# A change to a kernel

A Trainium2 kernel in Tile for eight cores. Each change is traced through the code before it is run; then its result is given, and at the end why.

## The reference

~~~python
import numpy as np
import jax
import jax.numpy as jnp
def _softmax(x, axis=-1):
    return jax.nn.softmax(x, axis=axis)
def _gelu(x):
    return jax.nn.gelu(x, approximate=True)
def _silu(x):
    return jax.nn.silu(x)
def _sigmoid(x):
    return jax.nn.sigmoid(x)
def _layernorm(x, axis=-1, eps=1e-05):
    m = jnp.mean(x, axis=axis, keepdims=True)
    v = jnp.var(x, axis=axis, keepdims=True)
    return (x - m) / jnp.sqrt(v + eps)
def _scatter_add(tgt, idx, src, axis=0):
    return tgt.at[idx].add(src)
def _segment_sum(src, seg, n):
    return jax.ops.segment_sum(src, seg, n)
kernel_name = 'mk_xattn_seq_d1_seqx_r4_28c815'
def setup_float32(seed: int=0):
    np.random.seed(seed)
    _w = jnp.asarray
    def _rec_inputs():
        import jax
        import jax.numpy as jnp
        _rk = jax.random.key(0)
        x = -0.0002928 + 1 * jax.random.normal(jax.random.fold_in(_rk, 1), (128, 128, 256), jnp.float32)
        _lenS = 128 - jax.random.randint(jax.random.fold_in(_rk, 7), (128,), 0, max(1, 128 // 4) + 1, jnp.int32)
        _lenS2 = 128 - jax.random.randint(jax.random.fold_in(_rk, 8), (128,), 0, max(1, 128 // 4) + 1, jnp.int32)
        _ctx_1024P = jax.random.normal(jax.random.fold_in(_rk, 11), (128, 16, 256), jnp.float32)
        _ctx_1024c = jax.random.dirichlet(jax.random.fold_in(_rk, 511), 0.3 * jnp.ones((16,), jnp.float32), (128, 128))
        _ctx_1024t = jnp.einsum('bsk,bkd->bsd', _ctx_1024c, _ctx_1024P)
        _ctx_1024t = _ctx_1024t * jax.lax.rsqrt(jnp.mean(jnp.square(_ctx_1024t)) + 1e-12) * 0.953939
        ctx_1024 = -1.39393e-06 + 0.999914 * (_ctx_1024t + 0.3 * jax.random.normal(jax.random.fold_in(_rk, 611), (128, 128, 256), jnp.float32))
        return (x, ctx_1024)
    x, ctx_1024 = _rec_inputs()
    def _L0_xattn_setup():
        import jax, jax.numpy as jnp
        import numpy as np
        D_MODEL = 256
        N_HEADS = 16
        D_K = D_MODEL // N_HEADS
        D_FF = 1024
        B, S = (2, 512)
        LN_EPS = 1e-05
        NEG_INF = -1e+30
        def layer_norm(x, g, b):
            mu = jnp.mean(x, axis=-1, keepdims=True)
            var = jnp.mean(jnp.square(x - mu), axis=-1, keepdims=True)
            return (x - mu) * jax.lax.rsqrt(var + LN_EPS) * g + b
        key = jax.random.key(0)
        ks = jax.random.split(key, 16)
        sd = 0.02
        inp = {'query': jax.random.normal(ks[0], (B, S, D_MODEL), jnp.float32), 'key': jax.random.normal(ks[1], (B, S, D_MODEL), jnp.float32), 'values': jax.random.normal(ks[2], (B, S, D_MODEL), jnp.float32), 'Wq': jax.random.normal(ks[3], (D_MODEL, D_MODEL), jnp.float32) * sd, 'bq': jnp.zeros((D_MODEL,), jnp.float32), 'Wk': jax.random.normal(ks[4], (D_MODEL, D_MODEL), jnp.float32) * sd, 'bk': jnp.zeros((D_MODEL,), jnp.float32), 'Wv': jax.random.normal(ks[5], (D_MODEL, D_MODEL), jnp.float32) * sd, 'bv': jnp.zeros((D_MODEL,), jnp.float32), 'Wo': jax.random.normal(ks[6], (D_MODEL, D_MODEL), jnp.float32) * sd, 'bo': jnp.zeros((D_MODEL,), jnp.float32), 'ln1_g': jnp.ones((D_MODEL,), jnp.float32), 'ln1_b': jnp.zeros((D_MODEL,), jnp.float32), 'W1': jax.random.normal(ks[7], (D_MODEL, D_FF), jnp.float32) * sd, 'b1': jnp.zeros((D_FF,), jnp.float32), 'W2': jax.random.normal(ks[8], (D_FF, D_MODEL), jnp.float32) * sd, 'b2': jnp.zeros((D_MODEL,), jnp.float32), 'ln2_g': jnp.ones((D_MODEL,), jnp.float32), 'ln2_b': jnp.zeros((D_MODEL,), jnp.float32), 'mask': 0}
        return inp
    _L0_xattn_all = _L0_xattn_setup()
    _L0_xattn_in = {k: v for k, v in _L0_xattn_all.items() if k in ('Wq', 'bq', 'Wk', 'bk', 'Wv', 'bv', 'Wo', 'bo', 'ln1_g', 'ln1_b', 'W1', 'b1', 'W2', 'b2', 'ln2_g', 'ln2_b')}
    del _L0_xattn_all
    return {'x': x, 'ctx_1024': ctx_1024, 'L0_xattn_Wq': _L0_xattn_in['Wq'], 'L0_xattn_bq': _L0_xattn_in['bq'], 'L0_xattn_Wk': _L0_xattn_in['Wk'], 'L0_xattn_bk': _L0_xattn_in['bk'], 'L0_xattn_Wv': _L0_xattn_in['Wv'], 'L0_xattn_bv': _L0_xattn_in['bv'], 'L0_xattn_Wo': _L0_xattn_in['Wo'], 'L0_xattn_bo': _L0_xattn_in['bo'], 'L0_xattn_ln1_g': _L0_xattn_in['ln1_g'], 'L0_xattn_ln1_b': _L0_xattn_in['ln1_b'], 'L0_xattn_W1': _L0_xattn_in['W1'], 'L0_xattn_b1': _L0_xattn_in['b1'], 'L0_xattn_W2': _L0_xattn_in['W2'], 'L0_xattn_b2': _L0_xattn_in['b2'], 'L0_xattn_ln2_g': _L0_xattn_in['ln2_g'], 'L0_xattn_ln2_b': _L0_xattn_in['ln2_b']}
def reference_float32(x, ctx_1024, L0_xattn_Wq, L0_xattn_bq, L0_xattn_Wk, L0_xattn_bk, L0_xattn_Wv, L0_xattn_bv, L0_xattn_Wo, L0_xattn_bo, L0_xattn_ln1_g, L0_xattn_ln1_b, L0_xattn_W1, L0_xattn_b1, L0_xattn_W2, L0_xattn_b2, L0_xattn_ln2_g, L0_xattn_ln2_b):
    import jax
    import jax.numpy as jnp
    def _L0_xattn_ref(query, key, values, Wq, bq, Wk, bk, Wv, bv, Wo, bo, ln1_g, ln1_b, W1, b1, W2, b2, ln2_g, ln2_b, mask):
        import jax, jax.numpy as jnp
        import numpy as np
        D_MODEL = 256
        N_HEADS = 16
        D_K = D_MODEL // N_HEADS
        D_FF = 1024
        B, S = (2, 512)
        LN_EPS = 1e-05
        NEG_INF = -1e+30
        def layer_norm(x, g, b):
            mu = jnp.mean(x, axis=-1, keepdims=True)
            var = jnp.mean(jnp.square(x - mu), axis=-1, keepdims=True)
            return (x - mu) * jax.lax.rsqrt(var + LN_EPS) * g + b
        b, s, d = query.shape
        q = (query @ Wq + bq).reshape(b, s, N_HEADS, D_K).transpose(0, 2, 1, 3)
        k = (key @ Wk + bk).reshape(b, s, N_HEADS, D_K).transpose(0, 2, 1, 3)
        v = (values @ Wv + bv).reshape(b, s, N_HEADS, D_K).transpose(0, 2, 1, 3)
        scores = jnp.einsum('bhqd,bhkd->bhqk', q, k) / jnp.sqrt(jnp.float32(D_K))
        i = jnp.arange(s)[:, None]
        j = jnp.arange(s)[None, :]
        allowed = j < i + mask
        scores = jnp.where(allowed, scores, NEG_INF)
        attn = jax.nn.softmax(scores, axis=-1)
        if mask == 0:
            attn = attn.at[:, :, 0, :].set(0.0)
        ctx = jnp.einsum('bhqk,bhkd->bhqd', attn, v)
        ctx = ctx.transpose(0, 2, 1, 3).reshape(b, s, d)
        attn_out = ctx @ Wo + bo
        x = layer_norm(query + attn_out, ln1_g, ln1_b)
        ffn = jax.nn.relu(x @ W1 + b1) @ W2 + b2
        out = layer_norm(x + ffn, ln2_g, ln2_b)
        return out
    x = _L0_xattn_ref(x, ctx_1024, ctx_1024, L0_xattn_Wq, L0_xattn_bq, L0_xattn_Wk, L0_xattn_bk, L0_xattn_Wv, L0_xattn_bv, L0_xattn_Wo, L0_xattn_bo, L0_xattn_ln1_g, L0_xattn_ln1_b, L0_xattn_W1, L0_xattn_b1, L0_xattn_W2, L0_xattn_b2, L0_xattn_ln2_g, L0_xattn_ln2_b, 0)
    return x
_drawn_inputs = setup_float32
def setup_float32(seed=0):
    import zlib
    import numpy as np
    out = dict(_drawn_inputs(seed))
    spreads = {'L0_xattn_bq': (0.0, 0.8),
     'L0_xattn_bk': (0.0, 0.8),
     'L0_xattn_bv': (0.0, 0.1),
     'L0_xattn_bo': (0.0, 0.1),
     'L0_xattn_ln1_g': (1.0, 0.2),
     'L0_xattn_ln1_b': (0.0, 0.1),
     'L0_xattn_b1': (0.0, 0.1),
     'L0_xattn_b2': (0.0, 0.1),
     'L0_xattn_ln2_g': (1.0, 0.2),
     'L0_xattn_ln2_b': (0.0, 0.1)}
    factors = {'L0_xattn_Wq': 8.0, 'L0_xattn_Wk': 8.0}
    for name, (base, spread) in spreads.items():
        noise = np.random.default_rng([zlib.crc32(name.encode()), seed]).standard_normal(out[name].shape)
        drawn = base * np.exp(spread * noise) if base else spread * noise
        out[name] = jnp.asarray(drawn.astype(out[name].dtype))
    for name, factor in factors.items():
        out[name] = (out[name] * factor).astype(out[name].dtype)
    return out
def setup_inputs():
    return {k: jnp.asarray(v).astype(jnp.bfloat16) for k, v in setup_float32(0).items()}
def reference(**inputs):
    out = reference_float32(**{k: v.astype(jnp.float32) for k, v in inputs.items()})
    return jax.tree.map(lambda v: v.astype(jnp.bfloat16), out)
~~~

## The kernel

This version passes the check below. Lines that stand in the diff are not repeated here, as marked.

~~~python
import numpy as np
import concourse.bass as bass
import concourse.tile as tile
from concourse import mybir
from concourse.libnrt import CoreAddress, get_dma_mask_from_physical, logical_to_physical_core_id
from concourse.masks import make_identity
F32 = mybir.dt.float32
BF = mybir.dt.bfloat16
I32 = mybir.dt.int32
ACT = mybir.ActivationFunctionType
OP = mybir.AluOpType
ET = mybir.EngineType
EPS = 1e-5
SHIFT = -12.0
P_ = "L0_xattn_"
NB = 16
GB = 4
NG = NB // GB
CHUNKS = [(0, 4), (4, 4), (8, 4), (12, 2), (14, 2)]
def input_shard_spec():
    ax = ("core_a", "core_b", "hbm")
    return {"x": (ax, None, None), "ctx_1024": (ax, None, None)}
def _peer(arm, rank):
    base = arm.logical - arm.logical % 8
    return CoreAddress.from_physical(logical_to_physical_core_id(base + rank, arm.node_id_4)), \
        logical_to_physical_core_id(base + rank, arm.node_id_4)
def kernel(tc, ins, outs):
    nc = tc.nc
    out = outs[0]
    x, c = ins["x"], ins["ctx_1024"]
    W = {k: ins[P_ + k] for k in ("Wq", "bq", "Wk", "bk", "Wv", "bv", "Wo", "bo", "ln1_g", "ln1_b",
                                  "W1", "b1", "W2", "b2", "ln2_g", "ln2_b")}
    from contextlib import ExitStack
    with ExitStack() as st:
        cons = st.enter_context(tc.sbuf_pool(name="cons", bufs=1))
# ... lines 36 to 42 stand in the diff
        wo = cons.tile([128, 2, 256], BF, name="wo")
        w1 = cons.tile([128, 2, 1024], BF, name="w1")
# ... lines 45 to 81 stand in the diff
        nc.vector.tensor_scalar(pbit[:], pidx[:], 16, None, OP.bitwise_and, OP.bypass)
        me = cons.tile([128, 1], F32, name="me")
# ... lines 84 to 114 stand in the diff
        for i, (s, n) in enumerate(CHUNKS):
            for b in range(s, s + n):
                chunk_of[b] = (i, b - s)
# ... lines 118 to 179 stand in the diff
                        for r2 in range(2):
                            rg = half * 2 + r2
                            kk = d["ke"] if par == 0 else d["ko"]
                            nc.tensor.matmul(s[:, rg, (t * 2 + par) * 128:(t * 2 + par + 1) * 128],
# ... lines 184 to 276 stand in the diff
                rank = arm.logical % 8
                tgt, tphys = _peer(arm, 0)
                if rank == 0:
                    if i == 0:
                        cc.wait_entry_barrier(synchronizes=[t[:] for t in recv])
                    total = 0
                    for r in range(1, 8):
                        _, ph = _peer(arm, r)
                        total += get_dma_mask_from_physical(ph, tphys).bit_count()
                    nc.sync.dma_start(out=out[s:s + n].rearrange("b s d -> s b d"), in_=ysend[i][:])
                    cc.wait_inc(cc.sems[i], total, acquire=[recv[i][:]])
                    for r in range(1, 8):
                        b0 = r * NB + s
                        nc.sync.dma_start(out=out[b0:b0 + n].rearrange("b s d -> s b d"),
                                          in_=recv[i][:, r - 1, :].rearrange("p (b d) -> p b d", b=n))
                else:
# ... lines 293 to 324 stand in the diff
~~~

## The check

Each version is built for the chip and then run in the instruction-level simulator with its race detector on. The run must end, and the outputs must be finite and agree with the reference within bounds. A version can fail by a data race, a semaphore race, a deadlock, NaN or inf, wrong values, a read of memory that it has not written, or a refusal by the build. The simulator fills memory that was never written with NaN and refuses most reads of bytes that still belong to an earlier tile. Tile gives a tile its slot at its first write; tiles of one tag take their slots in the order in which the code first writes them, while other ready work may be reordered; a deadlock over slots is found when the kernel is built.

## Change 1, to the kernel above

~~~diff
--- before.py
+++ after.py
@@ -36,7 +36,8 @@
         grp = st.enter_context(tc.sbuf_pool(name="grp", bufs=2))
         wk = st.enter_context(tc.sbuf_pool(name="wk", bufs=3))
         psS = st.enter_context(tc.psum_pool(name="psS", bufs=1))
-        ps = st.enter_context(tc.psum_pool(name="ps", bufs=4))
+        psY = st.enter_context(tc.psum_pool(name="psY", bufs=1))
+        ps = st.enter_context(tc.psum_pool(name="ps", bufs=3))
         wq = cons.tile([128, 2, 256], BF, name="wq")
         wkk = cons.tile([128, 2, 256], BF, name="wkk")
         wv = cons.tile([128, 2, 256], BF, name="wv")
@@ -45,37 +46,50 @@
         w2 = cons.tile([128, 8, 256], BF, name="w2")
         xs = [cons.tile([128, GB, 256], BF, name=f"xs{g}") for g in range(NG)]
         cs = [cons.tile([128, GB, 256], BF, name=f"cs{g}") for g in range(NG)]
-        prow = cons.tile([18, 128], BF, name="prow")
+        prow = cons.tile([14, 128], BF, name="prow")
         bvb = cons.tile([128, 256], BF, name="bvb")
         bob = cons.tile([128, 256], BF, name="bob")
         g2b = cons.tile([128, 256], BF, name="g2b")
         b2b = cons.tile([128, 256], BF, name="b2b")
-        b2l = cons.tile([1, 256], BF, name="b2l")
+        b2l = cons.tile([2, 256], BF, name="b2l")
+        def ldc(g):
+            nc.sync.dma_start(out=cs[g][:], in_=c[g * GB:(g + 1) * GB].rearrange("b s d -> s b d"))
         def ldx(g):
-            nc.sync.dma_start(out=cs[g][:], in_=c[g * GB:(g + 1) * GB].rearrange("b s d -> s b d"))
             nc.sync.dma_start(out=xs[g][:], in_=x[g * GB:(g + 1) * GB].rearrange("b s d -> s b d"))
+        def ldw(t, n):
+            nc.sync.dma_start(out=t[:], in_=W[n].rearrange("(t p) n -> p t n", p=128))
+        ldc(0)
+        ldw(wkk, "Wk")
         ldx(0)
-        for t, n in ((wkk, "Wk"), (wq, "Wq"), (wv, "Wv")):
-            nc.scalar.dma_start(out=t[:], in_=W[n].rearrange("(t p) n -> p t n", p=128))
+        ldw(wq, "Wq")
+        ldw(wv, "Wv")
         r = 0
         rows = {}
-        for n, k in (("bq", 2), ("bk", 2), ("ln1_g", 2), ("ln1_b", 2), ("b2", 2), ("b1", 8)):
-            nc.gpsimd.dma_start(out=prow[r:r + k, :], in_=W[n].rearrange("(t p) -> t p", p=128))
+        for n, k in (("bq", 2), ("ln1_g", 2), ("ln1_b", 2), ("b1", 8)):
+            nc.scalar.dma_start(out=prow[r:r + k, :], in_=W[n].rearrange("(t p) -> t p", p=128))
             rows[n] = r
             r += k
-        nc.gpsimd.dma_start(out=bvb[:], in_=W["bv"].rearrange("(o n) -> o n", o=1).broadcast_to([128, 256]))
-        nc.gpsimd.dma_start(out=bob[:], in_=W["bo"].rearrange("(o n) -> o n", o=1).broadcast_to([128, 256]))
-        nc.sync.dma_start(out=wo[:], in_=W["Wo"].rearrange("(t p) n -> p t n", p=128))
+        nc.scalar.dma_start(out=bvb[:], in_=W["bv"].rearrange("(o n) -> o n", o=1).broadcast_to([128, 256]))
+        ldw(wo, "Wo")
+        nc.sync.dma_start(out=bob[:], in_=W["bo"].rearrange("(o n) -> o n", o=1).broadcast_to([128, 256]))
+        ldc(1)
         ldx(1)
-        nc.sync.dma_start(out=w1[:], in_=W["W1"].rearrange("(t p) n -> p t n", p=128))
-        nc.sync.dma_start(out=w2[:], in_=W["W2"].rearrange("(t p) n -> p t n", p=128))
-        nc.gpsimd.dma_start(out=g2b[:], in_=W["ln2_g"].rearrange("(o n) -> o n", o=1).broadcast_to([128, 256]))
-        nc.gpsimd.dma_start(out=b2b[:], in_=W["ln2_b"].rearrange("(o n) -> o n", o=1).broadcast_to([128, 256]))
-        nc.gpsimd.dma_start(out=b2l[:], in_=W["b2"].rearrange("(o n) -> o n", o=1))
+        ldw(w1, "W1")
+        ldw(w2, "W2")
+        nc.sync.dma_start(out=b2l[0:1, :], in_=W["ln1_b"].rearrange("(o n) -> o n", o=1))
+        nc.sync.dma_start(out=b2l[1:2, :], in_=W["b2"].rearrange("(o n) -> o n", o=1))
+        nc.sync.dma_start(out=g2b[:], in_=W["ln2_g"].rearrange("(o n) -> o n", o=1).broadcast_to([128, 256]))
+        nc.sync.dma_start(out=b2b[:], in_=W["ln2_b"].rearrange("(o n) -> o n", o=1).broadcast_to([128, 256]))
+        ldc(2)
         ldx(2)
+        ldc(3)
         ldx(3)
+        nc.scalar.preload_act_table_set("natural_log_exp_and_others")
         ident = cons.tile([128, 128], BF, name="ident")
         make_identity(nc, ident[:])
+        identz = cons.tile([128, 128], BF, name="identz")
+        nc.gpsimd.tensor_copy(identz[:], ident[:])
+        nc.gpsimd.memset(identz[0:1, 0:1], 0.0)
         pidx = cons.tile([128, 1], I32, name="pidx")
         nc.gpsimd.iota(pidx[:], pattern=[[0, 1]], base=0, channel_multiplier=1)
         pbit = cons.tile([128, 1], I32, name="pbit")
@@ -84,31 +98,38 @@
         mo = cons.tile([128, 1], F32, name="mo")
         nc.vector.tensor_scalar(me[:], pbit[:], 0, None, OP.is_equal, OP.bypass)
         nc.vector.tensor_scalar(mo[:], pbit[:], 0, None, OP.not_equal, OP.bypass)
-        floor = cons.tile([128, 1], F32, name="floor")
-        nc.vector.tensor_scalar(floor[:], pidx[:], 0, 1e-37, OP.is_equal, OP.max)
-        ones1 = cons.tile([1, 128], BF, name="ones1")
-        nc.vector.memset(ones1[:], 1.0)
+        ones2 = cons.tile([2, 128], BF, name="ones2")
+        nc.vector.memset(ones2[:], 1.0)
+        epst = cons.tile([128, 1], F32, name="epst")
+        nc.vector.memset(epst[:], EPS)
         shift = cons.tile([128, 1], F32, name="shift")
         nc.vector.memset(shift[:], SHIFT)
-        epst = cons.tile([128, 1], F32, name="epst")
-        nc.vector.memset(epst[:], EPS)
-        nc.scalar.preload_act_table_set("natural_log_exp_and_others")
         vx = cons.tile([128, NB, 16, 17], BF, name="vx")
-        nc.gpsimd.memset(vx[:, :, :, 16:17], 1.0)
-        sums = cons.tile([128, NB, 16], F32, name="sums")
-        pcp = ps.tile([128, 32], BF, name="pcp", tag="mm")
-        nc.tensor.transpose(pcp[:, 0:18], prow[:], ident[0:18, 0:18])
-        pc = cons.tile([128, 18], F32, name="pc")
-        nc.vector.tensor_copy(pc[:], pcp[:, 0:18])
+        nc.vector.memset(vx[:, :, :, 16:17], 1.0)
+        rsum = cons.tile([128, NB, 16], F32, name="rsum")
+        pc = cons.tile([128, 14], F32, name="pc")
         bq = pc[:, rows["bq"]:rows["bq"] + 2]
-        bk = pc[:, rows["bk"]:rows["bk"] + 2]
         g1 = pc[:, rows["ln1_g"]:rows["ln1_g"] + 2]
-        bb1 = pc[:, rows["ln1_b"]:rows["ln1_b"] + 2]
-        fb1 = pc[:, rows["b1"]:rows["b1"] + 8]
-        bke = cons.tile([128, 2], F32, name="bke")
-        bko = cons.tile([128, 2], F32, name="bko")
-        nc.vector.tensor_scalar(bke[:], bk, me[:], None, OP.mult, OP.bypass)
-        nc.vector.tensor_scalar(bko[:], bk, mo[:], None, OP.mult, OP.bypass)
+        fb1r = pc[:, rows["b1"]:rows["b1"] + 8]
+        pcb = cons.tile([128, 14], BF, name="pcb")
+        fb1 = cons.tile([128, 8], F32, name="fb1")
+        dg = cons.tile([128, 2, 128], BF, name="dg")
+        def setup_params():
+            pcp = ps.tile([128, 32], BF, name="pcp", tag="mm")
+            nc.tensor.transpose(pcp[:, 0:14], prow[:], ident[0:14, 0:14])
+            nc.vector.tensor_copy(pc[:], pcp[:, 0:14])
+            nc.vector.tensor_copy(pcb[:], pcp[:, 0:14])
+        def setup_ffn():
+            p = ps.tile([128, 8], F32, name="pb1", tag="mm")
+            lb = rows["ln1_b"]
+            for f in range(8):
+                for k in range(2):
+                    nc.tensor.matmul(p[:, f:f + 1], w1[:, k, f * 128:(f + 1) * 128], pcb[:, lb + k:lb + k + 1],
+                                     start=k == 0, stop=k == 1)
+            nc.vector.tensor_tensor(fb1[:], p[:], fb1r, OP.add)
+            for k in range(2):
+                nc.vector.tensor_scalar(dg[:, k, :], ident[:], g1[:, k:k + 1], None, OP.mult, OP.bypass)
+                nc.vector.tensor_scalar(w1[:, k, :], w1[:, k, :], g1[:, k:k + 1], None, OP.mult, OP.bypass)
         recv = [cons.tile([128, 7, n * 256], BF, name=f"recv{i}") for i, (s, n) in enumerate(CHUNKS)]
         ysend = [cons.tile([128, n, 256], BF, name=f"ysend{i}") for i, (s, n) in enumerate(CHUNKS)]
         chunk_of = {}
@@ -118,62 +139,91 @@
         cc = st.enter_context(tc.collective(replica_groups=[list(range(8))],
                                             shared_outs=[t[:] for t in recv], sems=len(CHUNKS)))
         G = [dict() for _ in range(NG)]
-        def p_transpose(g):
-            d = G[g]
-            d["cT"] = grp.tile([128, 2, GB * 128], BF, name="cT", tag="cT")
-            d["xT"] = grp.tile([128, 2, GB * 128], BF, name="xT", tag="xT")
-            for src, dst, eng in ((cs[g], d["cT"], nc.vector), (xs[g], d["xT"], nc.vector)):
-                for h in range(2):
-                    tp = ps.tile([128, 2, 256], BF, name="tp", tag="mm")
-                    for j in range(2):
-                        for t in range(2):
-                            nc.tensor.transpose(tp[:, t, j * 128:(j + 1) * 128],
-                                                src[:, h * 2 + j, t * 128:(t + 1) * 128], ident[:])
-                    eng.tensor_copy(dst[:, :, h * 256:(h + 1) * 256], tp[:])
-        def p_k(g):
-            d = G[g]
-            d["ke"] = grp.tile([128, 2, GB * 128], BF, name="ke", tag="ke")
-            d["ko"] = grp.tile([128, 2, GB * 128], BF, name="ko", tag="ko")
-            for t in range(2):
-                p = ps.tile([128, 512], F32, name="pk", tag="mm")
+        A = {}
+        T = {"pe": 0.0, "act": 0.0, "dve": 0.0}
+        def pe(cyc):
+            T["pe"] += cyc / 1.95
+        def use(eng, ns):
+            T[eng] = max(T[eng], T["pe"]) + ns
+        def pick(act_ns, dve_ns):
+            a = max(T["act"], T["pe"]) + act_ns
+            d = max(T["dve"], T["pe"]) + dve_ns
+            e = "act" if a < d else "dve"
+            use(e, act_ns if e == "act" else dve_ns)
+            return e
+        def i_tp(g, which, h):
+            d = G[g]
+            src = cs[g] if which == "cT" else xs[g]
+            if h == 0:
+                d[which] = grp.tile([128, 2, GB * 128], BF, name=which, tag=which)
+            tp = ps.tile([128, 2, 256], BF, name="tp", tag="mm")
+            for j in range(2):
+                for t in range(2):
+                    nc.tensor.transpose(tp[:, t, j * 128:(j + 1) * 128],
+                                        src[:, h * 2 + j, t * 128:(t + 1) * 128], ident[:])
+            pe(512)
+            use("dve", 340)
+            nc.vector.tensor_copy(d[which][:, :, h * 256:(h + 1) * 256], tp[:])
+        def i_k(g, t):
+            d = G[g]
+            if t == 0:
+                d["ke"] = grp.tile([128, 2, GB * 128], BF, name="ke", tag="ke")
+                d["ko"] = grp.tile([128, 2, GB * 128], BF, name="ko", tag="ko")
+            p = ps.tile([128, 512], F32, name="pk", tag="mm")
+            for k in range(2):
+                nc.tensor.matmul(p[:], wkk[:, k, t * 128:(t + 1) * 128], d["cT"][:, k, :], start=k == 0, stop=k == 1)
+            pe(1024)
+            use("act", 580)
+            use("dve", 660)
+            nc.scalar.activation(d["ke"][:, t, :], p[:], ACT.Copy, scale=me[:])
+            nc.vector.tensor_scalar(d["ko"][:, t, :], p[:], mo[:], None, OP.mult, OP.bypass)
+        def i_q(g, t):
+            d = G[g]
+            if t == 0:
+                d["q"] = grp.tile([128, 2, GB * 128], BF, name="q", tag="q")
+            p = ps.tile([128, 512], F32, name="pq", tag="mm")
+            for k in range(2):
+                nc.tensor.matmul(p[:], wq[:, k, t * 128:(t + 1) * 128], d["xT"][:, k, :], start=k == 0, stop=k == 1)
+            pe(1024)
+            if pick(580, 660) == "act":
+                nc.scalar.activation(d["q"][:, t, :], p[:], ACT.Identity, bias=bq[:, t:t + 1])
+            else:
+                nc.vector.tensor_scalar(d["q"][:, t, :], p[:], bq[:, t:t + 1], None, OP.add, OP.bypass)
+        def i_v(g, h):
+            d = G[g]
+            p = ps.tile([128, 2, 16, 16], F32, name="pv", tag="mm")
+            for j in range(2):
+                b = h * 2 + j
                 for k in range(2):
-                    nc.tensor.matmul(p[:], wkk[:, k, t * 128:(t + 1) * 128], d["cT"][:, k, :],
-                                     start=k == 0, stop=k == 1)
-                nc.scalar.activation(d["ke"][:, t, :], p[:], ACT.Identity, bias=bke[:, t:t + 1], scale=me[:])
-                nc.vector.tensor_scalar(d["ko"][:, t, :], p[:], mo[:], bko[:, t:t + 1], OP.mult, OP.add)
-        def p_q(g):
-            d = G[g]
-            d["q"] = grp.tile([128, 2, GB * 128], BF, name="q", tag="q")
-            for t in range(2):
-                p = ps.tile([128, 512], F32, name="pq", tag="mm")
-                for k in range(2):
-                    nc.tensor.matmul(p[:], wq[:, k, t * 128:(t + 1) * 128], d["xT"][:, k, :],
-                                     start=k == 0, stop=k == 1)
-                nc.scalar.activation(d["q"][:, t, :], p[:], ACT.Identity, bias=bq[:, t:t + 1])
-        def p_v(g):
-            d = G[g]
-            for h in range(2):
-                p = ps.tile([128, 2, 16, 16], F32, name="pv", tag="mm")
-                for j in range(2):
-                    b = h * 2 + j
-                    for k in range(2):
-                        nc.tensor.matmul(p[:, j].rearrange("p h e -> p (h e)"), d["cT"][:, k, b * 128:(b + 1) * 128],
-                                         wv[:, k, :], start=k == 0, stop=k == 1)
-                b0 = g * GB + h * 2
-                nc.vector.tensor_tensor(vx[:, b0:b0 + 2, :, 0:16], p[:],
-                                        bvb[:].rearrange("p (o h e) -> p o h e", o=1, h=16).broadcast_to([128, 2, 16, 16]), OP.add)
-        def p_xb(g):
+                    nc.tensor.matmul(p[:, j].rearrange("p h e -> p (h e)"), d["cT"][:, k, b * 128:(b + 1) * 128],
+                                     wv[:, k, :], start=k == 0, stop=k == 1)
+            pe(1024)
+            use("dve", 600)
+            b0 = g * GB + h * 2
+            nc.vector.tensor_tensor(vx[:, b0:b0 + 2, :, 0:16], p[:],
+                                    bvb[:].rearrange("p (o h e) -> p o h e", o=1, h=16).broadcast_to([128, 2, 16, 16]),
+                                    OP.add)
+        def i_xb(g):
             d = G[g]
             d["xb"] = grp.tile([128, GB, 256], BF, name="xb", tag="xb")
             nc.gpsimd.tensor_tensor(d["xb"][:], xs[g][:],
                                     bob[:].rearrange("p (o n) -> p o n", o=1).broadcast_to([128, GB, 256]), OP.add)
-        A = {}
-        def a_scores(b):
+        def p_items(g):
+            it = []
+            for which in ("cT", "xT"):
+                for h in range(2):
+                    it.append((512, lambda which=which, h=h: i_tp(g, which, h)))
+            for fn in (i_k, i_q, i_v):
+                for t in range(2):
+                    it.append((1024, lambda fn=fn, t=t: fn(g, t)))
+            it.append((0, lambda: i_xb(g)))
+            return it
+        def e_scores(b):
             g, j = divmod(b, GB)
             d = G[g]
             s = psS.tile([128, 4, 512], F32, name="s", tag="s")
             e = wk.tile([128, 4, 512], BF, name="e", tag="e")
-            A[b] = e
+            A[b] = dict(e=e, s=s)
             for half in range(2):
                 for t in range(2):
                     for par in range(2):
@@ -184,93 +234,152 @@
                                              kk[rg * 32:(rg + 1) * 32, t, j * 128:(j + 1) * 128],
                                              d["q"][rg * 32:(rg + 1) * 32, t, j * 128:(j + 1) * 128],
                                              start=True, stop=True, tile_position=(rg * 32, 0))
-                eh = e[:, half * 2:half * 2 + 2, :]
-                nc.scalar.activation(eh, s[:, half * 2:half * 2 + 2, :], ACT.Exp, bias=shift[:], scale=0.25)
-                nc.gpsimd.affine_select(out=eh.rearrange("p a (h q) -> p (a h) q", q=128),
-                                        in_=eh.rearrange("p a (h q) -> p (a h) q", q=128),
-                                        pattern=[[0, 8], [1, 128]], compare_op=OP.is_ge, fill=0.0,
-                                        base=-1, channel_multiplier=-1)
-        def a_av(b):
-            g, j = divmod(b, GB)
-            e = A.pop(b)
+            pe(1200)
+        def e_exp(b, half):
+            e, s = A[b]["e"], A[b]["s"]
+            eh = e[:, half * 2:half * 2 + 2, :]
+            use("act", 1000)
+            nc.scalar.activation(eh, s[:, half * 2:half * 2 + 2, :], ACT.Exp, bias=shift[:], scale=0.25)
+            nc.gpsimd.affine_select(out=eh.rearrange("p a (h q) -> p (a h) q", q=128),
+                                    in_=eh.rearrange("p a (h q) -> p (a h) q", q=128),
+                                    pattern=[[0, 8], [1, 128]], compare_op=OP.is_ge, fill=0.0,
+                                    base=-1, channel_multiplier=-1)
+        def e_av(b):
+            a = A[b]
+            e = a["e"]
             o = ps.tile([128, 16, 17], F32, name="o", tag="mm")
-            for h in range(16):
+            order = [h for half in range(2) for h in range(16) if (h % 8) // 4 == half]
+            for h in order:
                 t, rem = divmod(h, 8)
                 rg, par = divmod(rem, 2)
                 col = (t * 2 + par) * 128
                 nc.tensor.matmul(o[:, h, :], e[:, rg, col:col + 128], vx[:, b, h, :], start=True, stop=True)
-            nc.vector.tensor_scalar(sums[:, b, :].rearrange("p (h o) -> p h o", o=1), o[:, :, 16:17], floor[:], None,
-                                    OP.max, OP.bypass)
-            rs = wk.tile([128, 16], F32, name="rs", tag="rs")
-            nc.vector.reciprocal(rs[:], sums[:, b, :])
+            pe(850)
+            use("dve", 510)
+            rs = rsum[:, b, :].rearrange("p (h o) -> p h o", o=1)
+            nc.vector.reciprocal(rs, o[:, :, 16:17])
             cx = wk.tile([128, 16, 16], BF, name="cx", tag="cx")
-            nc.vector.tensor_tensor(cx[:], o[:, :, 0:16],
-                                    rs[:].rearrange("p (h o) -> p h o", o=1).broadcast_to([128, 16, 16]), OP.mult)
+            nc.vector.tensor_tensor(cx[:], o[:, :, 0:16], rs.broadcast_to([128, 16, 16]), OP.mult)
+            a["cx"] = cx
+        def e_ctxT(b):
+            a = A[b]
             ctp = ps.tile([128, 2, 128], BF, name="ctp", tag="mm")
-            cxf = cx[:].rearrange("p h e -> p (h e)")
+            cxf = a["cx"][:].rearrange("p h e -> p (h e)")
             for t in range(2):
-                nc.tensor.transpose(ctp[:, t, :], cxf[:, t * 128:(t + 1) * 128], ident[:])
+                nc.tensor.transpose(ctp[:, t, :], cxf[:, t * 128:(t + 1) * 128], identz[:])
+            pe(256)
             ct = wk.tile([128, 2, 128], BF, name="ct", tag="ct")
-            nc.scalar.copy(ct[:], ctp[:])
+            use("dve", 200)
+            nc.vector.tensor_copy(ct[:], ctp[:])
+            a["ct"] = ct
+        def e_wo(b):
+            g, j = divmod(b, GB)
+            a = A[b]
             zp = ps.tile([128, 256], F32, name="zp", tag="mm")
             for t in range(2):
-                nc.tensor.matmul(zp[:], ct[:, t, :], wo[:, t, :], start=t == 0, stop=t == 1)
+                nc.tensor.matmul(zp[:], a["ct"][:, t, :], wo[:, t, :], start=t == 0, stop=t == 1)
+            pe(512)
+            use("dve", 750)
             z = wk.tile([128, 256], F32, name="z", tag="z")
             nc.vector.tensor_tensor(z[:], zp[:], G[g]["xb"][:, j, :], OP.add)
-            mv, rstd = ln_stats(z[:], "1")
+            bs = wk.tile([128, 6], F32, name="bs", tag="bs")
+            nc.vector.bn_stats(bs[:], z[:])
+            mv = wk.tile([128, 2], F32, name="mv", tag="mv")
+            nc.vector.bn_aggr(mv[:], bs[:])
+            a["z"], a["mv"] = z, mv
+        def e_rstd(b):
+            a = A[b]
+            a["rstd"] = rstd_of(a["mv"][:, 1:2], 1, "1")
+        def rstd_of(var, n, tg):
+            use("act", 300)
+            lv = wk.tile([128, n], F32, name="lv" + tg, tag="lv" + tg)
+            rstd = wk.tile([128, n], F32, name="rstd" + tg, tag="rstd" + tg)
+            nc.scalar.activation(lv[:], var, ACT.Ln, bias=epst[:])
+            nc.scalar.activation(rstd[:], lv[:], ACT.Exp, scale=-0.5)
+            return rstd
+        def e_xh(b):
+            a = A[b]
+            use("dve", 325)
             xh = wk.tile([128, 256], BF, name="xh", tag="xh")
-            nc.vector.tensor_scalar(xh[:], z[:], mv[:, 0:1], rstd[:], OP.subtract, OP.mult)
+            nc.vector.tensor_scalar(xh[:], a["z"][:], a["mv"][:, 0:1], a["rstd"][:], OP.subtract, OP.mult)
+            a["xh"] = xh
+        def e_x1T(b):
+            g, j = divmod(b, GB)
+            a = A.pop(b)
             xtp = ps.tile([128, 2, 128], BF, name="xtp", tag="mm")
             for t in range(2):
-                nc.tensor.transpose(xtp[:, t, :], xh[:, t * 128:(t + 1) * 128], ident[:])
+                nc.tensor.transpose(xtp[:, t, :], a["xh"][:, t * 128:(t + 1) * 128], ident[:])
+            pe(256)
             if j == 0:
                 G[g]["x1T"] = grp.tile([128, 2, GB * 128], BF, name="x1T", tag="x1T")
-            for t in range(2):
-                nc.scalar.activation(G[g]["x1T"][:, t, j * 128:(j + 1) * 128], xtp[:, t, :], ACT.Identity,
-                                     bias=bb1[:, t:t + 1], scale=g1[:, t:t + 1])
-        def ln_stats(z, n):
-            bs = wk.tile([128, 6], F32, name="bs" + n, tag="bs" + n)
-            nc.vector.bn_stats(bs[:], z)
-            mv = wk.tile([128, 2], F32, name="mv" + n, tag="mv" + n)
-            nc.vector.bn_aggr(mv[:], bs[:])
-            rstd = wk.tile([128, 1], F32, name="rstd" + n, tag="rstd" + n)
-            lv = wk.tile([128, 1], F32, name="lv" + n, tag="lv" + n)
-            nc.scalar.activation(lv[:], mv[:, 1:2], ACT.Ln, bias=epst[:])
-            nc.scalar.activation(rstd[:], lv[:], ACT.Exp, scale=-0.5)
-            return mv, rstd
-        def f_1(g, f0, f1):
-            d = G[g]
-            if f0 == 0:
+            dst = G[g]["x1T"][:, :, j * 128:(j + 1) * 128]
+            if pick(270, 200) == "act":
+                nc.scalar.copy(dst, xtp[:])
+            else:
+                nc.vector.tensor_copy(dst, xtp[:])
+        def i_f1(g, f, c0, cn):
+            d = G[g]
+            if f == 0 and c0 == 0:
                 d["h"] = grp.tile([128, 8, GB * 128], BF, name="h", tag="h")
-            for f in range(f0, f1):
-                p = ps.tile([128, 512], F32, name="pf", tag="mm")
-                for k in range(2):
-                    nc.tensor.matmul(p[:], w1[:, k, f * 128:(f + 1) * 128], d["x1T"][:, k, :],
-                                     start=k == 0, stop=k == 1)
-                if f % 2 == 0:
-                    nc.scalar.activation(d["h"][:, f, :], p[:], ACT.Relu, bias=fb1[:, f:f + 1])
-                else:
-                    nc.vector.tensor_scalar(d["h"][:, f, :], p[:], fb1[:, f:f + 1], 0.0, OP.add, OP.max)
-        def f_2(b):
+            p = ps.tile([128, 512], F32, name="pf", tag="mm")
+            for k in range(2):
+                nc.tensor.matmul(p[:, 0:cn], w1[:, k, f * 128:(f + 1) * 128], d["x1T"][:, k, c0:c0 + cn],
+                                 start=k == 0, stop=k == 1)
+            pe(2 * cn)
+            ho = d["h"][:, f, c0:c0 + cn]
+            if pick(145 + cn / 1.2, 125 + cn / 0.96) == "act":
+                nc.scalar.activation(ho, p[:, 0:cn], ACT.Relu, bias=fb1[:, f:f + 1])
+            else:
+                nc.vector.tensor_scalar(ho, p[:, 0:cn], fb1[:, f:f + 1], 0.0, OP.add, OP.max)
+        Y = {}
+        def i_f2a(b):
             g, j = divmod(b, GB)
             d = G[g]
-            p = ps.tile([128, 256], F32, name="py", tag="mm")
-            nc.tensor.matmul(p[:], ones1[:], b2l[:], start=True, stop=False)
+            if b % 2 == 0:
+                Y[b // 2] = dict(p=psY.tile([128, 2, 256], F32, name="py", tag="py"))
+            p = Y[b // 2]["p"][:, b % 2, :]
+            nc.tensor.matmul(p, ones2[:], b2l[:], start=True, stop=False)
             for k in range(2):
-                nc.tensor.matmul(p[:, k * 128:(k + 1) * 128], d["x1T"][:, k, j * 128:(j + 1) * 128], ident[:],
+                nc.tensor.matmul(p[:, k * 128:(k + 1) * 128], d["x1T"][:, k, j * 128:(j + 1) * 128], dg[:, k, :],
                                  start=False, stop=False)
-            for f in range(8):
-                nc.tensor.matmul(p[:], d["h"][:, f, j * 128:(j + 1) * 128], w2[:, f, :],
-                                 start=False, stop=f == 7)
-            mv, rstd = ln_stats(p[:], "2")
-            nb = wk.tile([128, 1], F32, name="nb", tag="nb")
-            nc.vector.tensor_scalar(nb[:], mv[:, 0:1], rstd[:], -1.0, OP.mult, OP.mult)
-            yh = wk.tile([128, 256], BF, name="yh", tag="yh")
-            nc.scalar.activation(yh[:], p[:], ACT.Identity, bias=nb[:], scale=rstd[:])
-            yg = wk.tile([128, 256], BF, name="yg", tag="yg")
-            nc.gpsimd.tensor_tensor(yg[:], yh[:], g2b[:], OP.mult)
-            i, o = chunk_of[b]
-            nc.gpsimd.tensor_tensor(ysend[i][:, o, :], yg[:], b2b[:], OP.add)
+            for f in range(4):
+                nc.tensor.matmul(p, d["h"][:, f, j * 128:(j + 1) * 128], w2[:, f, :], start=False, stop=False)
+            pe(1536)
+        def i_f2b(b):
+            g, j = divmod(b, GB)
+            d = G[g]
+            p = Y[b // 2]["p"][:, b % 2, :]
+            for f in range(4, 8):
+                nc.tensor.matmul(p, d["h"][:, f, j * 128:(j + 1) * 128], w2[:, f, :], start=False, stop=f == 7)
+            pe(1024)
+            if b % 2 == 1:
+                y = Y[b // 2]
+                y["mv"] = wk.tile([128, 2, 2], F32, name="mvy", tag="mvy")
+                use("dve", 820)
+                for i in range(2):
+                    bs = wk.tile([128, 6], F32, name="bsy", tag="bsy")
+                    nc.vector.bn_stats(bs[:], y["p"][:, i, :])
+                    nc.vector.bn_aggr(y["mv"][:, i, :], bs[:])
+                defer(1, lambda: y_rstd(b // 2))
+        def y_rstd(pr):
+            y = Y[pr]
+            y["rstd"] = rstd_of(y["mv"][:, :, 1], 2, "y")
+            defer(1, lambda: y_out(pr))
+        def y_out(pr):
+            y = Y.pop(pr)
+            for i in range(2):
+                b = pr * 2 + i
+                use("dve", 450)
+                yh = wk.tile([128, 256], BF, name="yh", tag="yh")
+                nc.vector.tensor_scalar(yh[:], y["p"][:, i, :], y["mv"][:, i, 0:1], y["rstd"][:, i:i + 1],
+                                        OP.subtract, OP.mult)
+                yg = wk.tile([128, 256], BF, name="yg", tag="yg")
+                nc.gpsimd.tensor_tensor(yg[:], yh[:], g2b[:], OP.mult)
+                ci, o = chunk_of[b]
+                nc.gpsimd.tensor_tensor(ysend[ci][:, o, :], yg[:], b2b[:], OP.add)
+                if o == CHUNKS[ci][1] - 1:
+                    pending_send.append(ci)
+        pending_send = []
         def send(i):
             s, n = CHUNKS[i]
             for arm in tc.SwitchCoreId(engines=[ET.Pool, ET.SP], n=128):
@@ -293,32 +402,93 @@
                     mask = get_dma_mask_from_physical(arm.pa.phys, tphys)
                     cc.remote_dma(recv[i][:, rank - 1, :], ysend[i][:].rearrange("p b d -> p (b d)"),
                                   remote_sem=cc.sems[i], pid=tgt.pnc, routing_id=tgt.rid, dma_engine_mask=mask)
-        def proj(g):
-            p_transpose(g)
-            p_k(g)
-            p_q(g)
-            p_v(g)
-            p_xb(g)
-        proj(0)
-        a_scores(0)
-        for g in range(NG + 1):
+        deferred = []
+        now = [0]
+        def defer(n, fn):
+            deferred.append((now[0] + n, fn))
+        def tick():
+            now[0] += 1
+            due = [f for n, f in deferred if n <= now[0]]
+            deferred[:] = [(n, f) for n, f in deferred if n > now[0]]
+            for f in due:
+                f()
+        def ffn_items(g, halves=1):
+            it = []
+            n = GB * 128 // halves
+            for hf in range(halves):
+                for f in range(8):
+                    it.append((2 * n, lambda f=f, hf=hf: i_f1(g, f, hf * n, n)))
+                for j in range(hf * GB // halves, (hf + 1) * GB // halves):
+                    it.append((1536, lambda j=j: i_f2a(g * GB + j)))
+                    it.append((1024, lambda j=j: i_f2b(g * GB + j)))
+            return it
+        st.enter_context(tc.manual_schedule(engines={ET.PE, ET.Activation, ET.DVE, ET.Pool}))
+        setup_params()
+        for _, f in p_items(0):
+            f()
+        setup_ffn()
+        SEG = 5
+        for G0 in range(NG):
+            items = []
+            if G0 + 1 < NG:
+                items += p_items(G0 + 1)
+            if G0 >= 1:
+                items += ffn_items(G0 - 1)
+            total = sum(c_ for c_, _ in items)
+            done = [0]
+            nseg = [0]
+            first_ok = 0 if G0 + 1 < NG else SEG + 1
+            span = GB * SEG - first_ok
+            def fill(last=False):
+                nseg[0] += 1
+                goal = total * max(0, nseg[0] - first_ok) / span
+                while items and (done[0] + items[0][0] / 2 <= goal or last):
+                    c_, f = items.pop(0)
+                    done[0] += c_
+                    f()
+                tick()
+                while pending_send:
+                    send(pending_send.pop(0))
             for j in range(GB):
-                b = g * GB + j
-                if g < NG:
-                    a_av(b)
-                    if j + 1 < GB:
-                        a_scores(b + 1)
-                if g >= 1:
-                    if j == 0:
-                        f_1(g - 1, 0, 8)
-                    f_2(b - GB)
-                if g < NG - 1:
-                    (p_transpose, p_k, p_q, p_v)[j](g + 1)
-                    if j == 3:
-                        p_xb(g + 1)
-                if g < NG - 1 and j == GB - 1:
-                    a_scores(b + 1)
-            if g >= 1:
-                for i, (s, n) in enumerate(CHUNKS):
-                    if s // GB == g - 1:
-                        send(i)
+                k = G0 * GB + j
+                e_scores(k)
+                e_exp(k, 0)
+                fill()
+                e_exp(k, 1)
+                if k >= 2:
+                    e_x1T(k - 2)
+                fill()
+                if k >= 1:
+                    e_ctxT(k - 1)
+                fill()
+                if k >= 1:
+                    e_wo(k - 1)
+                fill()
+                if k >= 1:
+                    e_rstd(k - 1)
+                fill(last=j == GB - 1)
+                if k >= 1:
+                    e_xh(k - 1)
+                e_av(k)
+        items = ffn_items(NG - 1, 2)
+        def fill_n(n):
+            for _ in range(n):
+                if items:
+                    items.pop(0)[1]()
+            tick()
+            while pending_send:
+                send(pending_send.pop(0))
+        k = NB
+        e_x1T(k - 2)
+        fill_n(2)
+        e_ctxT(k - 1)
+        fill_n(2)
+        e_wo(k - 1)
+        fill_n(2)
+        e_rstd(k - 1)
+        fill_n(2)
+        e_xh(k - 1)
+        fill_n(2)
+        e_x1T(k - 1)
+        while items or deferred or pending_send:
+            fill_n(2)
~~~

### Trace

1. Hunks in order.
   - Pools: `psY` bufs=1 is added and `ps` drops from 4 to 3.
   - Loads: `prow` shrinks to 14 rows, `b2l` becomes two rows, and DMAs move between queues.
   - Constants: `identz` is new. `floor`, `ones1`, `bke`, `bko` and `bb1` go. `ones2`, `rsum`, `pcb`, `fb1` and `dg` arrive.
   - Projections: `bk` is dropped and work is split into items.
   - Attention: `e_av` takes `nc.vector.reciprocal(rs, o[:, :, 16:17])` directly, and `e_ctxT` transposes with `identz`.
   - FFN: `w1` is scaled in place by `g1`, and y tiles come in pairs in `psY`.
   - Driver: `manual_schedule`, `defer`/`tick`, `fill` and `pending_send`.

2. PSUM space. `s` is [128,4,512] fp32, 8 KiB, four banks; `py` is 2×256×4 = 2 KiB, one bank; `ps` takes three. 4+1+3 = 8 banks, which just fits. SBUF growth is small constants plus pair statistics.

3. Parameter rows. bq is 0–1, ln1_g 2–3, ln1_b 4–5 and b1 6–13, so 14 rows. `setup_params()` writes `pc` and `pcb` before `i_q` or `setup_ffn` reads them. `b2l` row 0 is ln1_b and row 1 is b2; `ones2` contracts K=2, giving their sum. All bytes are written before use.

4. Is dropping `bk` legitimate? With k+bk, the score gains q·bk, constant over keys for one query. Softmax divides it out, so only the magnitude under the fixed `SHIFT` changes. With Wq and Wk at 0.16, score/4 has a spread of several units; exp(score/4 − 12) stays inside fp32. The me/mo masks still zero the unwanted head of each pair.

5. The fold of g1. `setup_ffn` computes W1ᵀ·ln1_b from the unscaled `w1`, then rescales `w1`; Tile orders the write after the reads. `dg` is diag(g1), so xh @ dg gives xh·g1, and `b2l` adds ln1_b. The residual and hidden inputs therefore equal the old x1. The algebra agrees.

6. Accumulation in `py`. Batch b uses 256 columns, and odd b opens with `start=True` in the same bank. The Trainium skill's PSUM page says that clears bits over the whole bank, not data. The even batch has already issued f=7 in `i_f2b`, and no later matmul adds to it. Its sum survives. In `pb1` each column finishes k=0,1 before the next starts.

7. Does the single `psY` slot deadlock? `defer(1, …)` inside a fill sets now+1, so that fill's own `tick` runs `y_rstd`, and the next fill's tick runs `y_out`.
   - At G0=1 the total is 8192+18432 = 26624, 1331 per segment. f2b of the second batch needs goal 20992, reached at segment 16; f2a of the third needs 22272, reached at segment 17.
   - That f2a is printed before `y_out`, so PE waits for `y_out` on DVE. In segment 17 the next f2b needs 23552 against a goal of 22630, so nothing else of PE stands before `y_out`.
   - DVE work ahead of `y_out` depends only on earlier PE work, and `rstd` was issued on ACT in segment 16. No cycle.
   - At G0=3: 18432/14 = 1317 per segment; f2b falls in segment 10, the third f2a in 11, its f2b in 12. Same result.
   - In the tail, four fills of f1 separate batch 13 from batch 14.

8. Is `x1T` complete before `i_f1`? For G0=1, p_items end at 8192 and the first f1 needs 8704, segment 7. `e_x1T(3)` is called at k=5 just before segment 7. For G0=3, `first_ok`=6, so work begins at segment 7, after `e_x1T(11)`. In the tail, the first half reads columns 0–255, batches 12 and 13, both written by then. `e_x1T(15)` comes before the second half starts. Closed by these counts.

9. Sends. `y_out` appends a chunk at its last member; pairs align with chunks (12,2) and (14,2), and all five are sent in order 0 to 4. The final loop runs until `items`, `deferred` and `pending_send` are empty. The wait in `send` is unchanged in the diff.

10. Operands. `ACT.Copy` with `scale=me[:]` takes a [128,1] operand, as the ScalarE page of the Trainium skill allows scales. Pool touches only SBUF in `identz`, `xb`, `yg` and `affine_select`. `y["mv"][:, :, 1]` is a strided [128,2] read.

11. Query 0 after `floor` is gone. `affine_select` keeps q − key − 1 ≥ 0, and e holds keys on partitions, queries on the free axis. For q=0 all 128 keys are filled with 0.0. So in `o`, partition 0 has 0 in columns 0..15 and 0 in column 16, for every head. The old `floor` made that sum 1 on partition 0. Now `reciprocal` takes 0, giving inf in `rsum[0, b, :]`. Then `cx` = `o[:, :, 0:16]` × rs = 0 × inf = NaN on partition 0, for every b, from the first `e_av(0)`.

12. Does `identz` close this? It zeroes entry [0,0], meant to drop query 0. The TensorE page of the Trainium skill gives a transpose as out = in.T @ identity, with the sum over partitions. If it multiplies as that formula reads, column n sums cx[p,m]·identz[p,n] over p, and p=0 contributes NaN × 0 = NaN in every column n, not only n=0. With multiplication, `ctp` becomes NaN for all 128 queries. A pure selection might give zero at column 0 and leave the rest clean, but the page does not promise that. Even then inf and NaN have stood in `rsum` and `cx`.

13. If the transpose spreads the NaN, `ct`, `zp`, `z`, bn statistics, `xh`, `x1T` and y all carry it to `out`. Nothing downstream removes it.

14. Weighing. Slots, banks, algebra and order close in steps 2 to 10. The unguarded 1/0 followed by 0 × inf is certain on every schedule and occurs at the first batch. The only doubt is how the transpose treats a NaN against a zero. The forecast is that non-finite values appear.

Verdict before the run: it produces NaN or inf (chance of passing: 27 in 100).

### Result

The version produced NaN or inf.

~~~text
concourse.bass_interp.WorkerFailure: Worker process crashed during simulation: 1 (exit code 1), 2 (exit code 1), 3 (exit code 1), 4 (exit code 1), 5 (exit code 1), 6 (exit code 1), 7 (exit code 1), 8 (exit code 1)
Worker 1 raised bass_rust.NonfiniteError: rsum_181 has 256 nonfinite elements, 0.78125%
(The other workers' errors are in this exception's `raised`, and on stderr.)
~~~

## Trying a fix

Step 11 found it. In `rsum_181` the 256 nonfinite elements are partition 0's 16 heads of the first batch, each counted 16 times through `rs.broadcast_to([128, 16, 16])`, 1/128 or 0.78125% of the elements read. The repair must bound column 16 above zero before `nc.vector.reciprocal`; in `e_av`, one clamp covers every batch.

~~~diff
--- before.py
+++ after.py
@@ -258,5 +258,6 @@
             use("dve", 510)
             rs = rsum[:, b, :].rearrange("p (h o) -> p h o", o=1)
-            nc.vector.reciprocal(rs, o[:, :, 16:17])
+            nc.vector.tensor_scalar(rs, o[:, :, 16:17], 1e-37, None, OP.max, OP.bypass)
+            nc.vector.reciprocal(rs, rs)
             cx = wk.tile([128, 16, 16], BF, name="cx", tag="cx")
             nc.vector.tensor_tensor(cx[:], o[:, :, 0:16], rs.broadcast_to([128, 16, 16]), OP.mult)
~~~

Partition 0 now gets 1e-37, whose reciprocal 1e37 is finite in fp32, and 0 × 1e37 leaves `cx` at zero whether or not `identz` drops query 0. Other rows keep their sums, as they did under the old floor. The patch adds one VectorE instruction and no tile, so slots and banks stand. The risk is a second fault in the paired `psY` tiles, the g1 fold or the sends that the first one hid. Chance of passing: 88 in 100.

The patched version passed the check.

The run confirms that the clamp before the division suffices; the patched version was not run on a chip. It cures the fault: the reciprocal stays finite and query 0's `cx` is a true zero. The pool split, the pairing and `identz` all stay; the cost is one more VectorE instruction in each `e_av`. `identz` now zeroes a row that is already zero and could go. The code shows no other unguarded reciprocal.

## Why change 1 failed

The rule is the check's own demand for finite values; the zero comes from the code. `affine_select` with `base=-1, channel_multiplier=-1` leaves query 0 no key, so its softmax sum is exactly 0, and a reciprocal of 0 is inf. Before the change, `floor` made partition 0's sum 1 ahead of the division, while `identz` acts only after it. This was not run on a chip, and whether the outputs would be wrong there stays open.

The trace in hindsight. The forecast was right, and step 11 decided it. One detail of step 7 is false: at G0=3 the second batch's f2b, the third f2a and its f2b fall in segments 16, 17 and 18. The numbers 10, 11 and 12 leave out `first_ok` = 6, which `fill` subtracts from `nseg[0]` and which step 8 counts. The spacing, and so the conclusion, is unchanged. The bank count of 8, the totals 8192, 18432 and 26624 and the other segment numbers recount as written. Steps 12 and 13, the spread of NaN through the transpose to `out`, were not shown by any run: the message names only `rsum`, and that doubt stays open. The patched version keeps the pool split, the `psY` pairing and the folds examined in steps 2 to 9 and passes, so the check found no fault in them.

To carry over. When a change removes a floor under a softmax sum and masks the empty row later, compute the reciprocal of that row's sum: a mask after the division leaves the inf in the tile that holds it.
